# Placement of the staged input tiles in the FFN stream buffer, attention plus quantised-FFN kernel

A Trainium2 kernel in raw Bass, reviewed for correctness before it was run.

## The reference

~~~python
import numpy as np
import jax
import jax.numpy as jnp
def _softmax(x, axis=-1):
    return jax.nn.softmax(x, axis=axis)
def _gelu(x):
    return jax.nn.gelu(x, approximate=True)
def _silu(x):
    return jax.nn.silu(x)
def _sigmoid(x):
    return jax.nn.sigmoid(x)
def _layernorm(x, axis=-1, eps=1e-05):
    m = jnp.mean(x, axis=axis, keepdims=True)
    v = jnp.var(x, axis=axis, keepdims=True)
    return (x - m) / jnp.sqrt(v + eps)
def _scatter_add(tgt, idx, src, axis=0):
    return tgt.at[idx].add(src)
def _segment_sum(src, seg, n):
    return jax.ops.segment_sum(src, seg, n)
kernel_name = 'mk_prb_d1_jaxref_r8_4614e4'
def setup_inputs(seed: int=0):
    np.random.seed(seed)
    _w = jnp.asarray
    def _L0_attn_setup():
        import jax, jax.numpy as jnp
        import numpy as np
        B, L, HID = (8, 1025, 128)
        H, KV, DH = (16, 4, 64)
        EPS = 1e-06
        ROPE_BASE = 10000.0
        def _rms_norm(x, w):
            var = jnp.mean(jnp.square(x), axis=-1, keepdims=True)
            return x * jax.lax.rsqrt(var + EPS) * w
        def _rotate_half(x):
            x1, x2 = jnp.split(x, 2, axis=-1)
            return jnp.concatenate([-x2, x1], axis=-1)
        def _rope_cache(seq_len, dim):
            inv_freq = 1.0 / ROPE_BASE ** (jnp.arange(0, dim, 2, dtype=jnp.float32) / dim)
            pos = jnp.arange(seq_len, dtype=jnp.float32)
            freqs = pos[:, None] * inv_freq[None, :]
            emb = jnp.concatenate([freqs, freqs], axis=-1)
            return (jnp.cos(emb), jnp.sin(emb))
        key = jax.random.key(seed)
        ks = jax.random.split(key, 5)
        s_in = 1.0
        s_q = float(np.sqrt(2.0 / (HID + H * DH)))
        s_kv = float(np.sqrt(2.0 / (HID + KV * DH)))
        s_o = float(np.sqrt(2.0 / (H * DH + HID)) / np.sqrt(2.0))
        return {'inputs': jax.random.normal(ks[0], (B, L, HID), jnp.float32) * s_in, 'Wq': jax.random.normal(ks[1], (H * DH, HID), jnp.float32) * s_q, 'Wk': jax.random.normal(ks[2], (KV * DH, HID), jnp.float32) * s_kv, 'Wv': jax.random.normal(ks[3], (KV * DH, HID), jnp.float32) * s_kv, 'Wo': jax.random.normal(ks[4], (HID, H * DH), jnp.float32) * s_o, 'q_norm_w': jnp.ones((DH,), jnp.float32), 'k_norm_w': jnp.ones((DH,), jnp.float32)}
    _L0_attn_in = _L0_attn_setup()
    def _L0_ffn_setup():
        import jax, jax.numpy as jnp
        import numpy as np
        GROUP = 16
        EPS = 1e-05
        def _dequant(q, scale):
            w = q.astype(jnp.float32) / 7.5 - 1.0
            return w * jnp.repeat(scale, GROUP, axis=1)
        def _qlora_linear(x, q, scale, bias, la, lb):
            w = _dequant(q, scale)
            base = jnp.einsum('btd,od->bto', x, w) + bias
            lora = jnp.einsum('btr,or->bto', jnp.einsum('btd,rd->btr', x, la), lb)
            return base + lora
        def _layernorm(x, g, b):
            mu = jnp.mean(x, axis=-1, keepdims=True)
            var = jnp.mean(jnp.square(x - mu), axis=-1, keepdims=True)
            return (x - mu) * jax.lax.rsqrt(var + EPS) * g + b
        key = jax.random.key(seed)
        ks = jax.random.split(key, 6)
        D, R, B, T = (128, 32, 8, 512)
        x = jax.random.normal(ks[0], (B, T, D), dtype=jnp.float32)
        qweights = jax.random.randint(ks[1], (6, D, D), 0, 16, dtype=jnp.int32)
        scales = jax.random.uniform(ks[2], (6, D, D // GROUP), dtype=jnp.float32)
        biases = jax.random.normal(ks[3], (6, D), dtype=jnp.float32) * 0.02
        lora_a = jax.random.normal(ks[4], (6, R, D), dtype=jnp.float32) * 0.02
        lora_b = jax.random.normal(ks[5], (6, D, R), dtype=jnp.float32) * 0.02
        ln_gamma = jnp.ones((3, D), dtype=jnp.float32)
        ln_beta = jnp.zeros((3, D), dtype=jnp.float32)
        return {'x': x, 'qweights': qweights, 'scales': scales, 'biases': biases, 'lora_a': lora_a, 'lora_b': lora_b, 'ln_gamma': ln_gamma, 'ln_beta': ln_beta}
    _L0_ffn_in = _L0_ffn_setup()
    _d = {'L0_attn_inputs': _L0_attn_in['inputs'], 'L0_attn_Wq': _L0_attn_in['Wq'], 'L0_attn_Wk': _L0_attn_in['Wk'], 'L0_attn_Wv': _L0_attn_in['Wv'], 'L0_attn_Wo': _L0_attn_in['Wo'], 'L0_attn_q_norm_w': _L0_attn_in['q_norm_w'], 'L0_attn_k_norm_w': _L0_attn_in['k_norm_w'], 'L0_ffn_qweights': _L0_ffn_in['qweights'], 'L0_ffn_scales': _L0_ffn_in['scales'], 'L0_ffn_biases': _L0_ffn_in['biases'], 'L0_ffn_lora_a': _L0_ffn_in['lora_a'], 'L0_ffn_lora_b': _L0_ffn_in['lora_b'], 'L0_ffn_ln_gamma': _L0_ffn_in['ln_gamma'], 'L0_ffn_ln_beta': _L0_ffn_in['ln_beta']}
    _x0 = _d['L0_attn_inputs']
    _d['L0_attn_inputs'] = jax.random.normal(jax.random.fold_in(jax.random.key(seed), 1), (4, 512, 128), dtype=_x0.dtype)
    del _x0
    return _d
def reference(L0_attn_inputs, L0_attn_Wq, L0_attn_Wk, L0_attn_Wv, L0_attn_Wo, L0_attn_q_norm_w, L0_attn_k_norm_w, L0_ffn_qweights, L0_ffn_scales, L0_ffn_biases, L0_ffn_lora_a, L0_ffn_lora_b, L0_ffn_ln_gamma, L0_ffn_ln_beta):
    def _L0_attn_ref(inputs, Wq, Wk, Wv, Wo, q_norm_w, k_norm_w):
        import jax, jax.numpy as jnp
        import numpy as np
        B, L, HID = (8, 1025, 128)
        H, KV, DH = (16, 4, 64)
        EPS = 1e-06
        ROPE_BASE = 10000.0
        def _rms_norm(x, w):
            var = jnp.mean(jnp.square(x), axis=-1, keepdims=True)
            return x * jax.lax.rsqrt(var + EPS) * w
        def _rotate_half(x):
            x1, x2 = jnp.split(x, 2, axis=-1)
            return jnp.concatenate([-x2, x1], axis=-1)
        def _rope_cache(seq_len, dim):
            inv_freq = 1.0 / ROPE_BASE ** (jnp.arange(0, dim, 2, dtype=jnp.float32) / dim)
            pos = jnp.arange(seq_len, dtype=jnp.float32)
            freqs = pos[:, None] * inv_freq[None, :]
            emb = jnp.concatenate([freqs, freqs], axis=-1)
            return (jnp.cos(emb), jnp.sin(emb))
        b, l, _ = inputs.shape
        q = (inputs @ Wq.T).reshape(b, l, H, DH)
        k = (inputs @ Wk.T).reshape(b, l, KV, DH)
        v = (inputs @ Wv.T).reshape(b, l, KV, DH)
        q = _rms_norm(q, q_norm_w).transpose(0, 2, 1, 3)
        k = _rms_norm(k, k_norm_w).transpose(0, 2, 1, 3)
        v = v.transpose(0, 2, 1, 3)
        l_img = l - 1
        cos, sin = _rope_cache(l_img, DH)
        cos = cos[None, None].astype(q.dtype)
        sin = sin[None, None].astype(q.dtype)
        q_img = q[:, :, 1:]
        k_img = k[:, :, 1:]
        q = jnp.concatenate([q[:, :, :1], q_img * cos + _rotate_half(q_img) * sin], axis=2)
        k = jnp.concatenate([k[:, :, :1], k_img * cos + _rotate_half(k_img) * sin], axis=2)
        rep = H // KV
        k = jnp.repeat(k, rep, axis=1)
        v = jnp.repeat(v, rep, axis=1)
        scores = jnp.einsum('bhqd,bhkd->bhqk', q, k)
        attn = jax.nn.softmax(scores.astype(jnp.float32), axis=-1).astype(q.dtype)
        out = jnp.einsum('bhqk,bhkd->bhqd', attn, v)
        out = out.transpose(0, 2, 1, 3).reshape(b, l, H * DH)
        return out @ Wo.T
    def _L0_ffn_ref(x, qweights, scales, biases, lora_a, lora_b, ln_gamma, ln_beta):
        import jax, jax.numpy as jnp
        import numpy as np
        GROUP = 16
        EPS = 1e-05
        def _dequant(q, scale):
            w = q.astype(jnp.float32) / 7.5 - 1.0
            return w * jnp.repeat(scale, GROUP, axis=1)
        def _qlora_linear(x, q, scale, bias, la, lb):
            w = _dequant(q, scale)
            base = jnp.einsum('btd,od->bto', x, w) + bias
            lora = jnp.einsum('btr,or->bto', jnp.einsum('btd,rd->btr', x, la), lb)
            return base + lora
        def _layernorm(x, g, b):
            mu = jnp.mean(x, axis=-1, keepdims=True)
            var = jnp.mean(jnp.square(x - mu), axis=-1, keepdims=True)
            return (x - mu) * jax.lax.rsqrt(var + EPS) * g + b
        h = x
        for blk in range(3):
            i0, i1 = (2 * blk, 2 * blk + 1)
            y = _qlora_linear(h, qweights[i0], scales[i0], biases[i0], lora_a[i0], lora_b[i0])
            y = _layernorm(y, ln_gamma[blk], ln_beta[blk])
            y = jax.nn.gelu(y, approximate=False)
            y = _qlora_linear(y, qweights[i1], scales[i1], biases[i1], lora_a[i1], lora_b[i1])
            h = y + h
        return h
    x = L0_attn_inputs
    xn = _layernorm(x, axis=-1)
    x = x + _L0_attn_ref(xn, L0_attn_Wq, L0_attn_Wk, L0_attn_Wv, L0_attn_Wo, L0_attn_q_norm_w, L0_attn_k_norm_w) + _L0_ffn_ref(xn, L0_ffn_qweights, L0_ffn_scales, L0_ffn_biases, L0_ffn_lora_a, L0_ffn_lora_b, L0_ffn_ln_gamma, L0_ffn_ln_beta)
    return x
_drawn_inputs = setup_inputs
def setup_inputs(seed=0):
    import zlib
    import numpy as np
    out = dict(_drawn_inputs(seed))
    spreads = {'L0_attn_q_norm_w': (1.0, 0.2),
     'L0_attn_k_norm_w': (1.0, 0.2),
     'L0_ffn_ln_gamma': (1.0, 0.2),
     'L0_ffn_ln_beta': (0.0, 0.1)}
    factors = {'L0_ffn_biases': 5.237, 'L0_ffn_lora_a': 5.305, 'L0_ffn_lora_b': 5.38}
    for name, (base, spread) in spreads.items():
        noise = np.random.default_rng([zlib.crc32(name.encode()), seed]).standard_normal(out[name].shape)
        drawn = base * np.exp(spread * noise) if base else spread * noise
        out[name] = jnp.asarray(drawn.astype(out[name].dtype))
    for name, factor in factors.items():
        out[name] = (out[name] * factor).astype(out[name].dtype)
    return out
~~~

## The kernel before

This version failed with a data race:

~~~text
RaceCondition: Single-core race (core 0)
WRITE(h) without proper synchronization with prior op READ(h) which is PE instruction #215, but this WRITE is only synchronized with PE instructions through #208.
Prior Instruction I-1966 :  PE Matmult wait:S[scratch_free0]>=16 out=[dt.float32@scratch_ps0_set:[[512, 128], [1, 128]]] in=[dt.float32@ident_set:[[128, 128], [1, 128]], dt.float32@h_set+512:[[2048, 128], [1, 128]]] start_tensor_calc=True stop_tensor_calc=True is_transpose=True tile_size=(128, 128) tile_position=(0, 0) 
Current Instruction I-5037 : DVE TensorScalarPtr wait:S[scratch_full1]>=16 out=[dt.float32@h_set+512:[[2048, 128], [1, 512]]] in=[dt.float32@scratch_ps1_set:[[512, 128], [1, 512]], dt.float32@bias_col_set+1:[[6, 128], [1, 1]], dt.float32@h_set:[[2048, 128], [1, 512]]] op0=AluOpType.add reverse0=False op1=AluOpType.add reverse1=False apply_transpose=False is_tensor_scalar_addr=False is_scalar_tensor_tensor=True is_tensor_tensor_scan=False negate_second_output=False  update:S[scratch_free1]++1
~~~

Parts that the change does not touch are left out, as marked.

~~~python
from contextlib import ExitStack
import numpy as np
import concourse.bass as bass
from concourse import mybir
from concourse.alu_op_type import AluOpType as ALU
F32 = mybir.dt.float32
F32R = mybir.dt.float32r
I32 = mybir.dt.int32
ACT = mybir.ActivationFunctionType
AX = mybir.AxisListType
B, L, D = 4, 512, 128
P = 128
NT = L // P
H, KV, DH = 16, 4, 64
HG = H // KV
NV = HG + 1
NQK = NV * DH
NPROJ = NQK + DH
RAW = NPROJ + 1
FB, R, QG = 3, 32, 16
LN_EPS, RMS_EPS = 1e-5, 1e-6
SLOTS = 16
GROUPS = 4
SCRATCH = {0: ("maxrow", 1), 1: ("ffn1", 0), 2: ("turn", 0), 3: ("turn", 1), 4: ("proj", 0), 5: ("proj", 1),
           6: ("proj", 2), 7: ("proj", 3), 8: ("ffn_turn", 0), 9: ("maxrow", 0), 10: ("turn", 2),
           11: ("out_turn", 0), 12: ("out_turn", 1), 13: ("out", 0), 14: ("ffn2", 0), 15: ("final", 0)}
STEP_0 = {0: ("turn_1", 0), 1: ("ffn1", 0), 2: ("turn_1", 1), 3: ("turn_1", 2), 4: ("maxrow", 1), 5: ("proj", 0),
          6: ("proj", 1), 7: ("proj", 2), 8: ("proj", 3), 9: ("ffn_turn", 0), 10: ("turn", 0), 11: ("maxrow", 0),
          12: ("turn", 1), 13: ("turn", 2), 14: ("ffn2", 0), 15: ("xn_turn", 1)}
STEP_0_MAX = {s: [(0, 8 + 2 * s), (0, 9 + 2 * s)] for s in range(4)}
STEP_0_MAX.update({s: [(1, 2 * s - 12), (1, 2 * s - 11)] for s in range(6, 14)})
def batch_uses(first, last):
    uses, count = {}, 0
    for g in range(GROUPS):
        for s in range(SLOTS):
            step_0 = first and g == 0
            kind, arg = STEP_0[s] if step_0 else SCRATCH[s]
            if first and s == 15 and g in (1, 2):
                kind, arg = "xn_turn", g + 1
            absent = {
                "ffn1": g == FB, "ffn_turn": g == FB, "ffn2": g == FB,
                "turn": last and g >= 2, "proj": last and g >= 1, "final": first or g > 0,
                "maxrow": last and g == 3 and arg == 0,
            }.get(kind, False)
            if not absent:
                uses[g, s] = (kind, arg, count)
                count += 1
    assert first or last or count % 2 == 0
    return uses, count
class Use:
    def __init__(self, number, batches_before, per_batch):
        self.bank = number % 2
        self.before = number // 2 + batches_before * (per_batch // 2)
def wait(eng, sem, value):
    if not isinstance(value, int) or value > 0:
        eng.wait_ge(sem, value)
def attention_ffn(nc, x, wq, wk, wv, wo, q_w, k_w, qweights, scales, biases, biases_t, lora_a, lora_b_t,
                  gamma_t, beta_t, cos, sin, identity, out):
    with ExitStack() as ctx:
        def sb(name, shape, dt=F32):
            return ctx.enter_context(nc.sbuf_tensor(name, shape, dt))
        def sem(name):
            return ctx.enter_context(nc.semaphore(name))
        xn_t = sb("xn_t", [P, B * L])
        xn_hi = sb("xn_hi", [P, L], F32R)
        xn_lo = sb("xn_lo", [P, L], F32R)
        w_hi = sb("w_hi", [P, KV, NPROJ], F32R)
        w_lo = sb("w_lo", [P, KV, NPROJ], F32R)
        w_o = sb("w_o", [P, H // 2, D])
        ident = sb("ident", [P, P])
        cos_w = sb("cos_w", [P, NT, NQK])
        sin_w = sb("sin_w", [P, NT, NQK])
        raw = [sb(f"raw{i}", [P, NT, RAW]) for i in range(GROUPS)]
        crossed = sb("crossed", [P, NT, NQK])
        rotated = [sb(f"rotated{i}", [P, NT, NQK]) for i in range(2)]
        ss = sb("ss", [P, NT * NV])
        sum_eps = sb("sum_eps", [P, NT * NV])
        rms_rs = sb("rms_rs", [P, NT * NV])
        minus_half = sb("minus_half", [P, NT * NV])
        rms_eps = sb("rms_eps", [P, NT * NV])
        early_ss = sb("early_ss", [P, NT * NV])
        early_sum_eps = sb("early_sum_eps", [P, NT * NV])
        early_rs = sb("early_rs", [P, NT * NV])
        ln_eps = sb("ln_eps", [P, B * NT])
        q_split = [sb(f"q_split{i}", [P, HG, L], F32R) for i in range(GROUPS)]
        q_hi = [sb(f"q_hi{i}", [P, HG, L], F32R) for i in range(GROUPS)]
        k_hi = [sb(f"k_hi{i}", [P, L], F32R) for i in range(GROUPS)]
        k_lo = [sb(f"k_lo{i}", [P, L], F32R) for i in range(GROUPS)]
        neg_max = [sb(f"neg_max{i}", [P, HG * NT]) for i in range(GROUPS)]
        max_row = [sb(f"max_row{i}", [8, P], F32R) for i in range(2)]
        probs = [sb(f"probs{i}", [P, NT, L]) for i in range(2)]
        inv_sum = [sb(f"inv_sum{i}", [P, NT]) for i in range(2)]
        o_tok = [sb(f"o_tok{i}", [P, NT, HG * DH]) for i in range(2)]
        o_t = sb("o_t", [P, 2, L])
        ln_stats = sb("ln_stats", [P, B * NT, 6])
        ln_mv = sb("ln_mv", [P, B * NT, 2])
        ln_var = sb("ln_var", [P, B * NT])
        ln_rs = sb("ln_rs", [P, B * NT])
        w_ffn = sb("w_ffn", [P, 2 * FB, D])
        bias_row = sb("bias_row", [P, FB, D])
        bias_col = sb("bias_col", [P, 2 * FB])
        gam = sb("gam", [P, FB])
        bet = sb("bet", [P, FB])
        h_all = sb("h", [P, FB + 1, L])
        h = [h_all[:, i, :] for i in range(FB + 1)]
        y_tok = sb("y_tok", [P, NT, D])
        f_stats = sb("f_stats", [P, NT, 6])
        f_mv = sb("f_mv", [P, NT, 2])
        f_var = sb("f_var", [P, NT])
        f_rs = sb("f_rs", [P, NT])
        y_t = sb("y_t", [P, L])
        out_tok = sb("out_tok", [P, NT, D])
        def bank(name):
            return ctx.enter_context(nc.psum_tensor(name, [P, 512], F32))
        score_ps = [bank(f"score_ps{i}") for i in range(2)]
        max_ps = [bank(f"max_ps{i}") for i in range(2)]
        pv_ps = [bank(f"pv_ps{i}") for i in range(2)]
        scratch_ps = [bank(f"scratch_ps{i}") for i in range(2)]
        x_in = [sem(f"x_in{b}") for b in range(B)]
        w_in = sem("w_in")
        w_o_in = sem("w_o_in")
        tab_in = sem("tab_in")
        ffn_in = sem("ffn_in")
        out_stored = sem("out_stored")
        consts_set = sem("consts_set")
        tables_set = sem("tables_set")
        ln_stat = sem("ln_stat")
        ln_agg = sem("ln_agg")
        ln_varred = sem("ln_varred")
        ln_rsdone = sem("ln_rsdone")
        xn_tok_ready = sem("xn_tok_ready")
        xn_hi_ready = sem("xn_hi_ready")
        xn_cur_ready = sem("xn_cur_ready")
        w_hi_ready = sem("w_hi_ready")
        w_lo_ready = sem("w_lo_ready")
        dve_step = sem("dve_step")
        deq = sem("deq")
        lora_ready = sem("lora_ready")
        h0_ready = sem("h0_ready")
        w_ffn_ready = sem("w_ffn_ready")
        scratch_full = [sem(f"scratch_full{i}") for i in range(2)]
        scratch_free = [sem(f"scratch_free{i}") for i in range(2)]
        squared = sem("squared")
        ss_ready = sem("ss_ready")
        x_again = sem("x_again")
        early_squared = sem("early_squared")
        early_ss_ready = sem("early_ss_ready")
        early_rms = sem("early_rms")
        pool_step = sem("pool_step")
        rotated_ready = sem("rotated_ready")
        hi_ready = sem("hi_ready")
        hi_copied = [sem(f"hi_copied{i}") for i in range(2)]
        max_full = sem("max_full")
        max_done = sem("max_done")
        max_placed = sem("max_placed")
        score_full = sem("score_full")
        exp_done = sem("exp_done")
        pv_full = sem("pv_full")
        inv_ready = sem("inv_ready")
        o_ready = sem("o_ready")
        streams_joined = sem("streams_joined")
        f_stat = sem("f_stat")
        f_agg = sem("f_agg")
        f_varred = sem("f_varred")
        f_rsdone = sem("f_rsdone")
        f_norm = sem("f_norm")
        x_tok = [f.rearrange("p (t d) -> p t d", d=D) for f in (y_t[:], h[1], h[3], out_tok[:].rearrange("p t d -> p (t d)"))]
        early_crossed = raw[3][:, :, 0:NQK]
        w_qkv = xn_t[:, L:4 * L].rearrange("p (g n) -> p g n", g=KV)
        probs0 = probs[0][:].rearrange("p a b -> p (a b)")
        early_squares = probs0[:, 0:NT * NQK].rearrange("p (t n) -> p t n", n=NQK)
        spare = probs[1][:].rearrange("p a b -> p (a b)")
        q_int = spare[:, 0:768].bitcast(I32)
        cos_sb = spare[:, 768:1024].rearrange("p (t d) -> p t d", d=DH)
        sin_sb = spare[:, 1024:1280].rearrange("p (t d) -> p t d", d=DH)
        w_rep = spare[:, 1280:1600].rearrange("p (j d) -> p j d", d=DH)
        w_swap = spare[:, 1600:1920].rearrange("p (j d) -> p j d", d=DH)
        la, lb = (f[0:R, :].rearrange("r (i d) -> r i d", d=D)
                  for f in (o_tok[1][:].rearrange("p a b -> p (a b)")[:, 0:2 * FB * D], probs0[:, NT * NQK:]))
        act_t = y_tok[:].rearrange("p t d -> p (t d)")
        deq_w = o_tok[0][:].rearrange("p a b -> p (a b)")[:, 0:2 * FB * D]
        scale_rep = o_t[:].rearrange("p a b -> p (a b)")[:, 0:2 * FB * D]
        PRO = [("xn_turn", 0)] + [("proj", 0, t) for t in range(NT)]
        PRO += [("proj", m, t) for m in (1, 2) for t in range(NT)] + [("turn", 0, j) for j in range(3)]
        PRO += [("maxrow", 0)]
        pro = {use: Use(n, 0, 0) for n, use in enumerate(PRO)}
        kinds = {"first": batch_uses(True, False), "mid": batch_uses(False, False), "last": batch_uses(False, True)}
        per_first, per_mid, per_last = (kinds[k][1] for k in ("first", "mid", "last"))
        def use_at(kind, b, g, s):
            use = kinds[kind][0].get((g, s))
            if not use:
                return None
            number = len(PRO) + use[2] + (0 if kind == "first" else per_first)
            return use[0], use[1], Use(number, 0 if kind == "first" else b - 1, per_mid)
        def out_before(kind, b):
            tail = per_mid - kinds["mid"][0][3, 13][2]
            return Use(len(PRO) + per_first - tail, b - 1, per_mid)
        epi = [Use(len(PRO) + per_first + (B - 2) * per_mid + per_last + n, 0, 0) for n in range(4)]
        def full(eng, u):
            eng.wait_ge(scratch_full[u.bank], u.before + 1)
            return scratch_ps[u.bank]
        def read(eng, u):
            eng.wait_ge(scratch_free[u.bank], u.before + 1)
        def halves(ap):
            return ap.rearrange("p t (j s d) -> p t j s d", s=2, d=half)
        def batches(eng, body):
            body("first", 0)
            with eng.Fori(1, B - 1) as b:
                body("mid", b)
            body("last", B - 1)
        FFN_LOADS = 3 + D // QG + FB + 3
        half = DH // 2
        ALL = slice(None)
        block = ctx.enter_context(nc.Block())
        @block.sync
        def _(sp):
            def load(dst, src, s):
                sp.dma_start(dst, src).then_inc(s, 16)
            for b in range(B):
                load(x_tok[b], x[b].rearrange("(t p) d -> p t d", p=P), x_in[b])
                if b == 0:
                    load(ident[:], identity, w_in)
                    load(w_qkv[:, :, 0:HG * DH], wq.rearrange("d (g n) -> d g n", g=KV), w_in)
                    load(w_qkv[:, :, HG * DH:NQK], wk.rearrange("d (g n) -> d g n", g=KV), w_in)
                    load(w_qkv[:, :, NQK:NPROJ], wv.rearrange("d (g n) -> d g n", g=KV), w_in)
                    load(cos_sb, cos.rearrange("(t p) d -> p t d", p=P), tab_in)
                    load(sin_sb, sin.rearrange("(t p) d -> p t d", p=P), tab_in)
                    for heads, w in ((slice(0, HG), q_w), (slice(HG, NV), k_w)):
                        n = heads.stop - heads.start
                        for dst, src in ((w_rep[:, heads, :], w), (w_swap[:, heads, 0:half], w[half:DH]),
                                         (w_swap[:, heads, half:DH], w[0:half])):
                            load(dst, src.partition_broadcast(n).partition_broadcast(P), tab_in)
            load(q_int.rearrange("p (i o) -> p i o", o=D), qweights.rearrange("i d o -> d i o"), ffn_in)
            for q in range(D // QG):
                load(scale_rep[q * QG:(q + 1) * QG, :].rearrange("p (i o) -> p i o", o=D),
                     scales[:, q, :].partition_broadcast(QG), ffn_in)
            load(la, lora_a.rearrange("i r d -> r i d"), ffn_in)
            load(lb, lora_b_t.rearrange("i r o -> r i o"), ffn_in)
            for i in range(FB):
                load(bias_row[:, i, :], biases[2 * i].partition_broadcast(P), ffn_in)
            load(bias_col[:], biases_t, ffn_in)
            load(gam[:], gamma_t, ffn_in)
            load(bet[:], beta_t, ffn_in)
            load(w_o[:], wo.rearrange("(c p) n -> p c n", p=P), w_o_in)
            def place_max(u, slot, part):
                read(sp, u)
                sp.dma_start(q_hi[slot][64:65, 2 * part:2 * part + 2, :].bitcast(F32),
                             max_row[part][:].bitcast(F32)).then_inc(max_placed, 16)
            def copy_hi(m, slot, pair):
                sp.wait_ge(hi_ready, m * 6 + 4 + 2 * pair)
                sp.dma_start(q_split[slot][0:64, 2 * pair:2 * pair + 2, :].bitcast(F32),
                             q_hi[slot][0:64, 2 * pair:2 * pair + 2, :].bitcast(F32)).then_inc(hi_copied[pair], 16)
            def slot(kind, b, g, s):
                return use_at(kind, b, g, s)[2]
            def body(kind, b):
                for g in range(GROUPS):
                    n = b * GROUPS + g
                    if kind == "first" and g == 0:
                        copy_hi(1, 1, 0)
                        copy_hi(1, 1, 1)
                        place_max(slot(kind, b, 0, 4), 0, 1)
                        place_max(slot(kind, b, 0, 11), 1, 0)
                        copy_hi(2, 2, 0)
                        copy_hi(2, 2, 1)
                        continue
                    place_max(slot(kind, b, g, 0), g, 1)
                    if use_at(kind, b, g, 3):
                        copy_hi(n + 2, (g + 2) % GROUPS, 0)
                    if not (kind == "last" and g == 3):
                        place_max(slot(kind, b, g, 9), (g + 1) % GROUPS, 0)
                    if use_at(kind, b, g, 10):
                        copy_hi(n + 2, (g + 2) % GROUPS, 1)
                    if g == 1 and kind != "first":
                        read(sp, slot(kind, b, 0, 15))
                        dst = out[B - 2:B - 1] if kind == "last" else out[bass.ds(b - 1, 1)]
                        sp.dma_start(dst.rearrange("o (t p) d -> p (o t) d", p=P), out_tok[:]).then_inc(out_stored, 16)
                    if g == 3:
                        if kind == "first":
                            read(sp, slot(kind, b, 2, 15))
                        else:
                            sp.wait_ge(out_stored, 16 * b)
                        src = x[bass.ds(b, 1)] if kind == "mid" else x[b:b + 1]
                        sp.dma_start(out_tok[:], src.rearrange("o (t p) d -> p (o t) d", p=P)).then_inc(x_again, 16)
            copy_hi(0, 0, 0)
            copy_hi(0, 0, 1)
            place_max(pro["maxrow", 0], 0, 0)
            batches(sp, body)
            read(sp, epi[3])
            sp.dma_start(out[B - 1].rearrange("(t p) d -> p t d", p=P), out_tok[:]).then_inc(out_stored, 16)
            sp.wait_ge(out_stored, 16 * B)
        @block.gpsimd
        def _(pool):
            for i in range(GROUPS):
                nc.gpsimd.memset(raw[i][:, :, NPROJ:RAW], 1.0)
            nc.gpsimd.memset(rms_eps[:], DH * RMS_EPS)
            nc.gpsimd.memset(ln_eps[:], LN_EPS)
            nc.gpsimd.memset(minus_half[:], -0.5).then_inc(consts_set, 1)
            pool.wait_ge(consts_set, 1)
            def layernorm_power(call, count, tiles):
                pool.wait_ge(ln_agg, count)
                nc.gpsimd.tensor_tensor(ln_var[:, tiles], ln_mv[:, tiles, 1], ln_eps[:, tiles],
                                        ALU.add).then_inc(ln_varred, 1)
                pool.wait_ge(ln_varred, call)
                nc.gpsimd.tensor_tensor(ln_rs[:, tiles], ln_var[:, tiles], minus_half[:, 0:tiles.stop - tiles.start],
                                        ALU.pow).then_inc(ln_rsdone, 1)
            layernorm_power(1, 1, slice(0, NT))
            pool.wait_ge(early_ss_ready, 1)
            nc.gpsimd.tensor_tensor(early_sum_eps[:], early_ss[:], rms_eps[:], ALU.add).then_inc(early_rms, 1)
            pool.wait_ge(early_rms, 1)
            nc.gpsimd.tensor_tensor(early_rs[:], early_sum_eps[:], minus_half[:], ALU.pow).then_inc(early_rms, 1)
            pool.wait_ge(tables_set, 2 * NT)
            def rotate(m, last_two, slot, parity, turned=(), between=None):
                r, dst = raw[slot], rotated[parity]
                steps = (m - 1) * 6
                for u in last_two:
                    read(pool, u)
                for u in turned:
                    full(pool, u)
                nc.gpsimd.tensor_tensor(dst[:], r[:, :, 0:NQK], r[:, :, 0:NQK], ALU.mult).then_inc(squared, 1)
                for s in range(2):
                    nc.gpsimd.tensor_tensor(halves(crossed[:])[:, :, :, s, :], halves(r[:, :, 0:NQK])[:, :, :, 1 - s, :],
                                            halves(sin_w[:])[:, :, :, s, :], ALU.mult).then_inc(pool_step, 1)
                pool.wait_ge(ss_ready, m)
                nc.gpsimd.tensor_tensor(sum_eps[:], ss[:], rms_eps[:], ALU.add).then_inc(pool_step, 1)
                nc.gpsimd.tensor_tensor(dst[:], r[:, :, 0:NQK], cos_w[:], ALU.mult).then_inc(pool_step, 1)
                if between:
                    between()
                pool.wait_ge(pool_step, steps + 4)
                nc.gpsimd.tensor_tensor(rms_rs[:], sum_eps[:], minus_half[:], ALU.pow).then_inc(pool_step, 1)
                nc.gpsimd.tensor_tensor(dst[:], dst[:], crossed[:], ALU.add).then_inc(pool_step, 1)
                pool.wait_ge(pool_step, steps + 6)
                d3 = dst[:].rearrange("p t (j d) -> p (t j) d", d=DH)
                nc.gpsimd.tensor_tensor(d3, d3, rms_rs[:].unsqueeze(2).to_broadcast([P, NT * NV, DH]),
                                        ALU.mult).then_inc(rotated_ready, 1)
            def ffn_power(k):
                pool.wait_ge(f_agg, k + 1)
                nc.gpsimd.tensor_tensor(f_var[:], f_mv[:, :, 1], ln_eps[:, 0:NT], ALU.add).then_inc(f_varred, 1)
                pool.wait_ge(f_varred, k + 1)
                nc.gpsimd.tensor_tensor(f_rs[:], f_var[:], minus_half[:, 0:NT], ALU.pow).then_inc(f_rsdone, 1)
            rotate(1, (pro["proj", 1, NT - 2], pro["proj", 1, NT - 1]), 1, 1)
            rotate(2, (pro["proj", 2, NT - 2], pro["proj", 2, NT - 1]), 2, 0, [pro["turn", 0, j] for j in (1, 2)],
                   between=lambda: ffn_power(0))
            layernorm_power(2, 2, slice(NT, B * NT))
            def body(kind, b):
                for g in range(GROUPS):
                    n = b * GROUPS + g
                    step_0 = kind == "first" and g == 0
                    if g < FB and not step_0:
                        ffn_power(b * FB + g)
                    proj = (7, 8) if step_0 else (6, 7)
                    if use_at(kind, b, g, 7):
                        rotate(n + 3, [use_at(kind, b, g, s)[2] for s in proj], (g + 3) % GROUPS, (g + 3) % 2)
            batches(pool, body)
        @block.scalar
        def _(act):
            def copy(u, dst, src):
                nc.scalar.activation(dst, full(act, u)[src], ACT.Copy).then_inc(scratch_free[u.bank], 1)
            def copy_raw(u, slot, t):
                copy(u, raw[slot][:, t, 0:NPROJ], (slice(None), slice(0, NPROJ)))
            def round_hi(u, slot, j):
                ps = full(act, u)
                for k in range(2):
                    if j == 0:
                        dst, src = k_hi[slot][64 * k:64 * k + 64, :], ps[64:128, :]
                    else:
                        dst, src = q_hi[slot][0:64, 2 * j - 2 + k, :], ps[64 * k:64 * k + 64, :]
                    nc.scalar.activation(dst, src, ACT.Copy).then_inc(hi_ready, 1)
# ... lines 368 to 400 left out
            def body(kind, b):
                for g in range(GROUPS):
                    n = b * GROUPS + g
                    for s in range(SLOTS):
# ... lines 405 to 429 left out
                        elif what == "out" and g == 1:
                            copy(u, y_t[:], ALL)
            batches(act, body)
            for pair in range(2):
                copy(epi[pair], o_t[:, pair, :], ALL)
        @block.tensor
        def _(pe):
# ... lines 437 to 498 left out
            for use in PRO:
                u = pro[use]
                if use[0] == "xn_turn":
                    pe.wait_ge(xn_tok_ready, 1)
                    turn4(u, lambda t: x_tok[0][:, t, :])
                elif use[0] == "proj":
                    pe.wait_ge(xn_cur_ready, 1)
# ... lines 506 to 521 left out
            def body(kind, b):
                for g in range(GROUPS):
                    n = b * GROUPS + g
                    for s in range(SLOTS):
# ... lines 526 to 554 left out
                        elif what == "xn_turn":
                            pe.wait_ge(xn_tok_ready, arg + 1)
                            turn4(u, lambda t: x_tok[arg][:, t, :])
                        elif what == "ffn_turn":
                            pe.wait_ge(f_norm, b * FB + g + 1)
# ... lines 560 to 564 left out
                        elif what == "final":
                            read(pe, use_at(kind, b, 0, 13)[2])
                            turn4(u, lambda t: y_t[:, t * P:(t + 1) * P])
                        if kind == "first" and g == 0:
                            for m, tile in STEP_0_MAX.get(s, []):
# ... lines 570 to 583 left out
            read(pe, epi[2])
            turn4(epi[3], lambda t: y_t[:, t * P:(t + 1) * P])
        @block.vector
        def _(dve):
            def x_stats(b):
                dve.wait_ge(x_in[b], 16)
                for t in range(b * NT, (b + 1) * NT):
                    last = nc.vector.bn_stats(ln_stats[:, t, :], x_tok[b][:, t - b * NT, :])
                last.then_inc(ln_stat, 1)
            def x_aggregate(b):
# ... lines 594 to 597 left out
            def x_norm(b):
                dve.wait_ge(ln_rsdone, 1 if b == 0 else 2)
                for t in range(b * NT, (b + 1) * NT):
                    last = nc.vector.tensor_scalar(x_tok[b][:, t - b * NT, :], x_tok[b][:, t - b * NT, :], ln_mv[:, t, 0:1],
                                                   ln_rs[:, t:t + 1], ALU.subtract, ALU.mult)
                last.then_inc(xn_tok_ready, 1)
# ... lines 604 to 642 left out
            def add_out(u, before=None):
                if before:
                    read(dve, before)
                nc.vector.tensor_tensor(y_t[:], full(dve, u)[:], y_t[:], ALU.add).then_inc(scratch_free[u.bank], 1)
            def final_rows(u, b):
                dve.wait_ge(x_again, b * 16)
                rows = out_tok[:].rearrange("p t d -> p (t d)")
                nc.vector.tensor_tensor(rows, full(dve, u)[:], rows, ALU.add).then_inc(scratch_free[u.bank], 1)
            def rotate_0():
# ... lines 652 to 703 left out
            def body(kind, b):
                for g in range(GROUPS):
                    n = b * GROUPS + g
                    for s in range(SLOTS):
# ... lines 708 to 758 left out
                        if g == 2 and s == 15:
                            read(dve, use_at(kind, b, 2, 13)[2])
                            read(dve, use_at(kind, b, 2, 14)[2])
                            nc.vector.tensor_tensor(y_t[:], y_t[:], h[FB], ALU.add).then_inc(streams_joined, 1)
                        if what == "ffn1":
                            dve.wait_ge(f_stat, k)
# ... lines 765 to 778 left out
def kernel(**inputs):
# ... lines 780 to 800 left out
    aps = {name: nc.dram_tensor(name, a.shape, mybir.dt.from_np(a.dtype), kind="ExternalInput").ap()
           for name, a in arrays.items()}
    out = nc.dram_tensor("out", (B, L, D), F32, kind="ExternalOutput").ap()
# ... lines 804 to 807 left out
~~~

## The change

The four input batches are staged in token-major form in buffers that are idle early on, normalised there, and transposed into `xn_t`. Batches 1 to 3 are transposed late, in the last scratch slot of the first three steps of the first batch. The change stages batch 1 in the third FFN stream buffer `h[2]` instead of `h[1]`, since the first FFN block fills `h[1]` one slot before that transpose. No space, semaphore or instruction is added.

~~~diff
--- before.py
+++ after.py
@@ -163,9 +163,9 @@
         f_agg = sem("f_agg")
         f_varred = sem("f_varred")
         f_rsdone = sem("f_rsdone")
         f_norm = sem("f_norm")
-        x_tok = [f.rearrange("p (t d) -> p t d", d=D) for f in (y_t[:], h[1], h[3], out_tok[:].rearrange("p t d -> p (t d)"))]
+        x_tok = [f.rearrange("p (t d) -> p t d", d=D) for f in (y_t[:], h[2], h[3], out_tok[:].rearrange("p t d -> p (t d)"))]
         early_crossed = raw[3][:, :, 0:NQK]
         w_qkv = xn_t[:, L:4 * L].rearrange("p (g n) -> p g n", g=KV)
         probs0 = probs[0][:].rearrange("p a b -> p (a b)")
         early_squares = probs0[:, 0:NT * NQK].rearrange("p (t n) -> p t n", n=NQK)
~~~

## The check

The check is the build for the chip, then a run in the instruction-level simulator with its race detector on. The run must end, and the outputs must be finite and agree with the reference within bounds. The ways it can end:

A. it passes
B. a data race: two accesses to the same memory (SBUF, PSUM or DRAM) that nothing orders, a PSUM bank conflict among them
C. a semaphore race: a wait that different increments can meet, or an increment or clear that is not ordered with a wait and can change what the wait sees
D. deadlock or hang: instructions wait on each other for ever, whether the build finds the cycle, the simulator stops, or the run times out
E. NaN or inf turns up in an output or on the way
F. wrong values: finite, but they differ from the reference by more than the check allows
G. a read of memory that was never written or still holds another tile's data, or an access out of bounds
H. the build refuses the kernel: no space, an operand or instruction that the hardware rules do not allow, or a check of the builder such as low-precision accumulation
I. the chip stops the program with an error

## The review, before the run

**The reported race.** `STEP_0` has `14: ("ffn2", 0), 15: ("xn_turn", 1)`. `PRO` holds 1+4+8+3+1 = 17 uses, so these are uses 31 and 32. Use 31 is bank 1 and its reader waits for `scratch_full1>=16`. Use 32 is bank 0 and PE waits for `scratch_free0>=16`. Both values match the message. DVE wrote `h[1]` for use 31 with nothing behind PE's later read for use 32, and no wait could repair that without moving work. A different buffer is the right kind of cure.

**`h[2]` as `x_tok[1]`.** The writers are the load (`x_in[1]`) and `x_norm(1)` on DVE. The reader at (0,15) runs after `pe.wait_ge(xn_tok_ready, arg + 1)`, which is 2. The next writer of `h[2]` is ffn2 of block 1 at (1,14).
- That is use 17+16+14 = 47, bank 1, so DVE waits for `scratch_full1>=24`.
- Reaching 24 needs the matmul of use 47, which PE issues after use 32. The Trainium skill's TensorE page says that matmuls start and complete in program order, so the transposes have read `h[2]` by then.
- The same chain (`x_norm` → `xn_tok_ready` → PE → `scratch_full`) orders the two DVE writes.
- The first FFN reads of `h[2]` come in step 2, after that write.

**`h[3]` as `x_tok[2]`.** It is read at (1,15), use 48, and overwritten by ffn2 at (2,14), use 63. Safe by the same argument.

**`out_tok` as `x_tok[3]`.** It is read at (2,15). SP reloads it in step 3 after `read(sp, slot(kind, b, 2, 15))`. That release follows the copier's wait on the transpose. Safe.

**`y_t` as `x_tok[0]`.** It is read by use 0. ACT's `copy(u, y_t[:], ALL)` comes only at (1,13), behind a later `scratch_full`. Safe.

**`y_t` over batches.** The `final` transpose waits for the release at (b,0,13). The next ACT copy at (b,1,13) waits for a PE product issued after that transpose. Before `h[FB]` is added, DVE waits for the releases of (2,13) and (2,14).

**Scratch counts.** The first batch has 16+16+16+12 = 60 uses. A middle batch has 16+15+15+12 = 58, which is even, so bank parity holds over the loop. The last has 16+11+8+4 = 39. `out_before` takes the use at (3,13), which is last in both the first and the middle batches, so `tail` = 1 fits both.

**`out_tok` stores and reloads.** Stores happen in batches 1, 2 and 3, and `sp.wait_ge(out_stored, 16 * b)` matches. `x_again` gains 16 in each batch, and `final_rows` waits for `b * 16`. The final wait for 64 matches three stores plus the epilogue's.

**Aliases.** `w_qkv` lies in `xn_t[:, L:4L]`, which late transposes overwrite. The projections of step 0 have consumed the split weights before use 32. The other named aliases use `raw[3]`, `probs`, `o_tok`, `o_t` and `y_tok`; none lies in `h`.

**Deadlock.** No wait is added. The old run executed PE's (0,15) read, so the chain through Pool's second layer-norm call, `ln_rsdone` and `x_norm(1)` is live.

**Shapes and numerics.** `h[2]` is [128, 512] like `h[1]`, and the rearranged view is identical. Arithmetic is unchanged.

**Least trust.** The old run stopped in step 0, so it gives no evidence for steps 1 to 3, the middle loop, the last batch or the epilogue. The refresh of `xn_hi` and `xn_lo` between (0,8) and (1,4), the refill of `h[0]` for the next batch, and the DVE order after `streams_joined` sit in lines left out. A use of `h[2]` as scratch there would also break the change, but the scratch views are all declared together and none names it. The choice of `h[3]` and `out_tok` for batches 2 and 3 follows the rule that `h[2]` satisfies for batch 1: stage it where no FFN block writes before the transpose.

Chances: A 0.68, B 0.17, C 0.03, D 0.03, E 0.01, F 0.05, G 0.01, H 0.01, I 0.01.

Forecast: A

## The result

The version passed the check.

## Why

**The one fault shown is removed by moving the staged tile.** The failing run reports PE reading `h_set+512`, which is `h[1]`, under `scratch_free0>=16`, and DVE writing all 512 columns of `h[1]`, among them the 128 that PE read, under `scratch_full1>=16`. `PRO` holds 17 uses, so (0,14) `ffn2` is use 31 on bank 1 and (0,15) `xn_turn` is use 32 on bank 0. Use 31's product was issued before PE reached use 32, so waiting for it told DVE nothing about the transpose. The kernels differ in one line, and the new one passes, so this pair of runs decides the cause.

**`h[2]` has the distance that `h[1]` lacked.** Step g's `ffn2` fills `h[g+1]`. The report shows this for step 0, and the add of `h[FB]` after `read(dve, use_at(kind, b, 2, 14)[2])` agrees for step 2.
- The first overwrite of `h[2]` by an FFN block is therefore at (1,14), use 17+16+14 = 47, where DVE waits for `scratch_full1` to reach 24.
- The matmul of use 47 follows use 32 in PE's order. The Trainium skill's TensorE page says that matmuls start and complete in program order, so the transposes are finished.

**The transpose sees normalised data.** `pe.wait_ge(xn_tok_ready, arg + 1)` waits for 2, and `x_norm` adds one per batch after its last tile. A wait on `arg` alone would be met by batch 0, so that wait would no longer order PE's read of `h[2]` behind `x_norm(1)` (not run).

**Batches 2 and 3 keep the same rule.** Batch 2 in `h[3]` is read at use 48 and overwritten at use 63. Batch 3 in `out_tok` is read at use 64, and SP's reload of that buffer in the first batch comes behind `read(sp, slot(kind, b, 2, 15))`.

**Nearby choices would fail (not run).** Staging batch 1 in `h[3]` and batch 2 in `h[2]` brings the race back one step later: use 47 writes `h[2]` while use 48 reads it. Staging batch 1 in `h[0]` puts it over a live stream, since the reported DVE instruction reads `h_set` at offset 0 as its residual in step 0.

**Counts are untouched.** The batches use 60, 58 and 39 scratch slots. The even 58 keeps bank parity across the loop's two trips. No semaphore, wait or instruction is added.

**What stays open.** The failing run names one conflict and says nothing of later ones; their absence rests on the passing run. The orders of the `xn_hi`/`xn_lo` refresh and the `h[0]` refill stand in lines left out, so the pass covers them but the printed code does not explain them. Nor does a pass show how much slack the waits have.

## On a chip

No run on a chip is shown. The Trainium skill's ScalarE page measures `exp` there at up to 165 ULP from the true result for inputs in [1, 2), and nothing shown says whether the simulator reproduces that error or how much margin the output bounds leave. Whether the simulator models every chip hazard is also not shown.

## The review in hindsight

The forecast was right. The deciding step was numbering the uses: 31 and 32 for the old conflict, checked against both values in the report, then 47 as the first overwrite of `h[2]` and a wait for 24 that only a later PE matmul can satisfy. The review also searched the declared views for another user of `h[2]` and checked the staging places of the other batches.

One sentence goes too far: "no wait could repair that without moving work". DVE could have waited for the product of use 32, `scratch_full0` at 17, before writing `h[1]`. The printed waits show no cycle against it: use 32 waits for bank 0 to be freed by use 30 and for `xn_tok_ready`, and in the failing run PE's transpose came before DVE's write for use 31. The kernel already uses this device in Pool's `rotate`, with `for u in turned:` and `full(pool, u)`. Such a repair was not run, and part of DVE's order is left out, but the review ruled it out without working it through. The forecast did not depend on it.

The 0.17 left on a data race was reasonable, since the old run had stopped in step 0.

## What to carry to other kernels

When a staged buffer borrows space from a later pipeline stage, number the last read of the borrowed data and the first write of the owner in the shared sequence of uses. A wait on an earlier product does not cover a read issued after it; a wait on a later product of the same in-order tensor engine can, so check that its increment sits on that matmul itself and that only that matmul or a later one can meet the wait. Check every staged batch against this rule, because exchanging two buffers that are each free at some time can bring the same conflict back one step later.
